# A change to a kernel

A Trainium2 kernel in raw Bass. Each change is traced through the code before it is run; then its result is given, and at the end why.

## The inputs

The reference program's inputs, by name, type and shape:

~~~text
x: float32 [4, 256, 128]
ctx_1024: float32 [4, 512, 128]
g_xattn: float32 [2]
g_ffn: float32 [2]
L0_xattn_scale_factor: float32 [1]
L0_xattn_dropout_p: float32 [1]
L0_ffn_clip_x: float32 [1]
L0_ffn_clip_down: float32 [1]
L0_ffn_w_gate: float32 [352, 128]
L0_ffn_w_up: float32 [352, 128]
L0_ffn_w_down: float32 [128, 352]
L1_xattn_w_sim: float32 [384]
L1_xattn_b_sim: float32 [1]
L1_xattn_W_qv: float32 [512, 128]
L1_xattn_b_qv: float32 [128]
L1_ffn_ln_gamma: float32 [128]
L1_ffn_ln_beta: float32 [128]
L1_ffn_Wr: float32 [8, 128]
L1_ffn_W12: float32 [8, 1024, 128]
L1_ffn_W3: float32 [8, 128, 512]
~~~

## The kernel

This version passes the check below. Parts that the changes do not touch are left out, as marked.

~~~python
from contextlib import ExitStack
import numpy as np
import concourse.bass as bass
from concourse import mybir
F32 = mybir.dt.float32
F32R = mybir.dt.float32r
F16 = mybir.dt.float16
U32 = mybir.dt.uint32
ALU = mybir.AluOpType
ACT = mybir.ActivationFunctionType
X = mybir.AxisListType.X
P = 128
NB = 4
NT = 8
TPB = NT // NB
NJ = 4
KEYS = NJ * P
TOK = NT * P
HALF = TOK // 2
GT = NT // 2
FI = 352
FC = [(0, 128), (128, 128), (256, 96)]
NE = 8
FF = 512
NF = FF // P
WP = 2 * FF // NF
TOPK = 2
CAP = -(-(-(-TOK * TOPK * 5 // 4)) // NE)
SC = [(0, 128), (128, 128), (256, CAP - 256)]
NC = len(SC)
WS = NC * P
WR = 3
XG = 4
EPS = 1e-5
LOG_EXP = "natural_log_exp_and_others"
QMAX = 127.0
MAGIC = 1.5 * 2.0 ** 23
CLAMP = 10000.0
TOK_BIAS = 2048.0
C_W1, C_W2, C_W3, C_GAMMA, C_BETA = 0, 1, 2, 3, 4
C_GATES = 5
C_CLIPS = 9
C_BSIM = 11
C_WR = 12
C_BQV = C_WR + NE
N_SMALL = C_BQV + P
K_ID, K_ONES, K_EXP = 0, P, 2 * P
K_MAGIC, K_NMAGIC = (K_EXP + NT * NE + k for k in range(2))
N_C32 = K_NMAGIC + 1
H_ID, H_TRI, H_ONES, H_SLOT, H_TOK = 0, P, 2 * P, 3 * P, 3 * P + WS
N_C16 = H_TOK + NT * NE
def build(nc, x, ctx_keys, ctx_T, small, w_gate, w_up, w_down, w_qv, w12_T, w3_T, c32_in, c16_in, out):
# ... lines 53 to 56 left out
    z_rows = nc.dram_tensor("z_rows", (TOK, P), F32, kind="Internal").ap()
    z_tok = z_rows.rearrange("(i p) d -> p i d", p=P)
    with ExitStack() as stack:
        def sb(name, shape, dt=F32):
            return stack.enter_context(nc.sbuf_tensor(name, shape, dt))
        def sem(name):
            return stack.enter_context(nc.semaphore(name))
        bank = [stack.enter_context(nc.psum_tensor(f"bank{n}", [P, HALF], F32)) for n in range(8)]
# ... lines 65 to 68 left out
        sm = sb("sm", [P, N_SMALL])
# ... lines 70 to 82 left out
        eps_col, eps2_col = eps_cols[:, 0:1], eps_cols[:, 1:2]
        tg = sb("tg", [P, 4])
# ... lines 85 to 108 left out
        zT = {k: sb(f"zT_{k}", [P, NT, P]) for k in "ac"}
# ... lines 110 to 115 left out
        gsum = sb("gsum", [P, NT])
# ... lines 117 to 147 left out
        hqT, xb, ehT = tqc, tq, x0
# ... lines 149 to 158 left out
        ytmp = dtmp
        x3 = x3_wt[:, 0:NT * P].rearrange("p (i d) -> p i d", d=P)
        def rt(name, *shape, dt=F32):
            return sb(name, [P, *shape], dt)
# ... lines 163 to 188 left out
        ehT_last, gsum_ready = sem("ehT_last"), sem("gsum_ready")
# ... lines 190 to 197 left out
        zT_ready = {k: sem(f"zTr_{k}") for k in "acn"}
# ... lines 199 to 209 left out
        lqT_ready, c_psum, cb_ready, hqT_ready, ehT_ready, xb_ready = (
            sem(n) for n in ("lqT_ready", "c_psum", "cb_ready", "hqT_ready", "ehT_ready", "xb_ready"))
        mbest_ready, mT_psum, nM_ready, nMB_psum, pm_ready, pw_ready, hb_psum, weff_ready = (
            sem(n) for n in ("mbest_ready", "mT_psum", "nM_ready", "nMB_psum", "pm_ready", "pw_ready", "hb_psum",
                             "weff_ready"))
        proj_ready, x3_ready, logits_psum, ls_ready, ex_ready, mask_ready, rank_psum = (
            sem(n) for n in ("proj_ready", "x3_ready", "logits_psum", "ls_ready", "ex_ready", "mask_ready",
                             "rank_psum"))
# ... lines 218 to 226 left out
        KST_BANK = (7, 5, 7, 6)
        ROW_BANK = (6, 4, 3, 2)
        ENC_BANK = (5, 4, 5, 5)
        SMALL, PROJ = bank[6], bank[7]
        OWN = (SMALL, SMALL, PROJ, PROJ)
        TH_DVE, TH_ACT, TH_POOL = (1,), (0, 3, 4), (2, 5)
        HQ_ORDER = (1, 0, 2, 3, 4, 5)
        SLOT_BANK = (7, 5, 4)
        def y_out(e, c):
            m = SC[c][1]
            if e == NE - 1 and c:
                return bank[5 + c][0:m, 0:P]
            return bank[4 + e % 2][0:m, c * P:(c + 1) * P]
        S_C, S_M, S_H, S_DEN, S_LOG, S_ROW = 0, NT, 2 * NT, 3 * NT, 8 * NT, P
        block = stack.enter_context(nc.Block())
        def wsl(k):
            return slice(k * P, (k + 1) * P) if k < 6 else slice(6 * P, 6 * P + FI)
        @block.sync
        def _(sp):
            sp.dma_start(xs[:, :], scale_rows).then_inc(rows_in, 16)
            sp.dma_start(x0[:, 0:TPB, :], x_tok[:, 0:TPB, :]).then_inc(x_in, 16)
            sp.dma_start(c32[:, :], c32_in).then_inc(c32_in_s, 16)
            sp.dma_start(sm[:, :], small).then_inc(small_in, 16)
            keys_tok = ctx_keys.rearrange("b (j p) d -> p (b j) d", p=P)
            sp.dma_start(keys[:, 0:NJ, :], keys_tok[:, 0:NJ, :]).then_inc(keys_in, 16)
# ... lines 252 to 260 left out
            def load_w12(e):
                if e >= WR:
                    n = e - WR
                    sp.wait_ge(wl_pool, n + 1) if n < 2 else sp.wait_ge(wl_ready, NF * (n - 1))
                sp.dma_start(w12[:, e % WR, :], w12_T[:, e, :]).then_inc(w12_in[e], 16)
            for e in range(NE):
# ... lines 267 to 271 left out
            for b in range(NB):
                tiles = slice(b * TPB, (b + 1) * TPB)
                sp.wait_ge(x3_ready, b + 1)
                sp.dma_start(out_tok[:, tiles, :], x3[:, tiles, :]).then_inc(out_init, 16)
                sp.wait_ge(z_pool["n"], (b + 1) * TPB) if b < NB - 1 else sp.wait_ge(z_ready["n"], TPB)
                sp.dma_start(z_tok[:, tiles, :], z["n"][:, tiles, :]).then_inc(rows_out, 16)
            for e in range(WR + 2, NE):
                load_w12(e)
# ... lines 280 to 282 left out
        def _(pool):
            steps = [0]
            def link(ins):
                steps[0] += 1
                ins.then_inc(pool_step, 1)
                pool.wait_ge(pool_step, steps[0])
            pool.memset(eps_cols[:, 0:1], EPS).then_inc(eps_ready, 1)
            pool.wait_ge(eps_ready, 1)
            pool.memset(eps_cols[:, 1:2], EPS * EPS).then_inc(eps_ready, 1)
            pool.wait_ge(eps_ready, 2)
            for k in (2, 5):
# ... lines 294 to 307 left out
            def pool_normalise(k, b, src):
                pool.wait_ge(rstd_ready[k], b + 1)
                for i in range(b * TPB, (b + 1) * TPB):
                    pool.tensor_scalar(z[k][:, i, :], src[:, i, :], mv[k][:, i, 0:1], rstd[k][:, i:i + 1],
                                       ALU.subtract, ALU.mult).then_inc(z_pool[k], 1)
            def spread_max(k):
                pool.wait_ge(am_ready[k], 1)
                pool.partition_all_reduce(gmx[k][:, :], am1[k][:, :], P, bass.bass_isa.ReduceOp.max)\
                    .then_inc(gmx_ready[k], 1)
# ... lines 317 to 335 left out
            for i in range(NT):
                pool.wait_ge(x2_ready, i // TPB + 1)
                pool.tensor_tensor(xb[:, i, :], x2[:, i, :], tgb[:, :], ALU.add).then_inc(xb_ready, 1)
            for b in range(NB + 1):
                if b < NB - 1:
# ... lines 341 to 346 left out
            def gather(e):
                if e == 0:
                    pool.wait_ge(rows_known, 1)
                if e >= XG:
                    pool.wait_ge(xgT_psum, e - XG + 1)
                for c, (_, m) in enumerate(SC):
                    pool.indirect_dma_start(xg[0:m, e % XG, c, :], None, z_rows,
                                            bass.IndirectOffsetOnAxis(ap=idx_g[0:m, c, e:e + 1], axis=0))\
                        .then_inc(gathered[e % XG], 16)
            def scatter(e):
                if e:
                    pool.wait_ge(added, 16 * len(SC) * e)
                else:
                    pool.wait_ge(slots_ready, 1)
                for c, (_, m) in enumerate(SC):
                    pool.wait_ge(y_ready, NC * e + c + 1)
                    pool.indirect_dma_start(out_rows, bass.IndirectOffsetOnAxis(ap=idx_s[0:m, c, e:e + 1], axis=0),
                                            ye[0:m, e % 2, c, :], None, bounds_check=TOK - 1, oob_is_err=False,
                                            compute_op=ALU.add).then_inc(added, 16)
# ... lines 366 to 375 left out
        def _(act):
            steps = [0]
            def link(ins):
                steps[0] += 1
                ins.then_inc(act_step, 1)
                act.wait_ge(act_step, steps[0])
            def rsqrt_guess(k, lo, hi, n, p=P, scale=1.0, bias=eps_col):
                act.wait_ge(var_ready[k], n)
                link(act.activation(lnv[k][0:p, lo:hi], mv[k][0:p, lo:hi, 1], ACT.Ln, bias=bias[0:p, :], scale=scale))
                act.activation(y0[k][0:p, lo:hi], lnv[k][0:p, lo:hi], ACT.Exp, scale=-0.5)\
                    .then_inc(guess_ready[k], 1)
# ... lines 387 to 391 left out
            act.wait_ge(small_in, 16)
            act.activation(tg[:, :], sm[:, C_GATES:C_GATES + 4], ACT.Tanh).then_inc(tanh_done, 1)
            act.preload_act_table_set(LOG_EXP)
            act.wait_ge(keys_in, 16)
            act.wait_ge(scol_ready, 1)
            for n in range(NJ // 2):
                act.activation(ks[:, n, :], keys[:, n, :], ACT.Copy, scale=scol[:, n:n + 1]).then_inc(ks0_ready, 1)
            def take_ksT(b):
                act.wait_ge(ksT_psum, b + 1)
                act.activation(ksT[:, b, :], bank[KST_BANK[b]][:, :], ACT.Copy).then_inc(ksT_ready, 1)
            rsqrt_guess("a", TPB, NT, 2)
            take_ksT(0)
            act.activation(sg_e[:, :], sm[:, C_CLIPS:C_CLIPS + 2], ACT.Exp, scale=-1.0).then_inc(sigexp_done, 1)
            def softmax_exp(k, i):
                act.wait_ge(max_ready[k], i + 1)
                if i >= 2:
                    act.wait_ge(pT_psum[k], i - 1)
                act.activation(probs[:, i % 2, :], bank[i % 2][:, :], ACT.Exp, bias=nmax[k][:, i:i + 1],
                               accum_out=psum_p[k][:, i:i + 1]).then_inc(exp_ready[k], 1)
            def take_probsT(k, i):
                b, t = divmod(i, TPB)
                act.wait_ge(pT_psum[k], i + 1)
                if b >= 2:
                    act.wait_ge(attn_ready[k], (i - 2 * TPB) + 1 if k == "a" else b - 1)
                act.activation(probsT[:, b % 2, :, t, :], bank[2 + i % 2][:, :].rearrange("p (j t) -> p j t", t=P),
                               ACT.Copy).then_inc(pT_ready[k], 1)
# ... lines 418 to 421 left out
            for i in range(NT):
                b, t = divmod(i, TPB)
                take_probsT("a", i)
                if b and t == 0:
                    rsqrt_guess("f", (b - 1) * TPB, b * TPB, b)
                if i + 2 < NT:
                    softmax_exp("a", i + 2)
                if i == 0:
                    take_ksT(3)
            rsqrt_guess("f", NT - TPB, NT, NB)
            act.wait_ge(wT_psum, 1)
            act.activation(wguT[:, :, :].rearrange("p k m -> p (k m)"), bank[7].bitcast(F16)[:, 0:6 * P], ACT.Copy)\
# ... lines 434 to 441 left out
            act.wait_ge(qs_ready["x"], 1)
            act.activation(tq[:, GT:NT, :], z["f"][:, GT:NT, :], ACT.Identity, bias=magic_col,
                           scale=qinv["x"][:, 0:1]).then_inc(tq_ready, 1)
            act.wait_ge(qT_psum, 1)
            act.activation(qT[:, 0:HALF], bank[0][:, :], ACT.Identity, bias=nmagic_col).then_inc(qT_half0, 1)
            for n in range(6):
                m = FC[n % 3][1]
# ... lines 449 to 451 left out
                act.activation(sil[0:m, n % 3, :], bank[2 + 2 * (n % 3)][0:m, :], ACT.Silu,
                               scale=sgu[0:m, n % 3:n % 3 + 1]).then_inc(sil_ready, 1)
            act.preload_act_table_set(LOG_EXP)
            act.wait_ge(qs_ready["h"], 1)
            for n in TH_ACT:
# ... lines 457 to 459 left out
                act.activation(th[0:m, n % 4, :], h[0:m, c, half * HALF:(half + 1) * HALF], ACT.Identity,
                               bias=magic_col[0:m, :], scale=qinv["h"][0:m, 0:1]).then_inc(th_ready, 1)
            def guess_c(b):
                rsqrt_guess("c", b * TPB, (b + 1) * TPB, b + 1)
            def take_lqT(b):
                act.wait_ge(zT_ready["c"], b + 1)
                act.activation(lqT[:, b * TPB:(b + 1) * TPB, :], zT["c"][:, b * TPB:(b + 1) * TPB, :], ACT.Identity,
                               bias=sm[:, C_W2:C_W2 + 1], scale=sm[:, C_W3:C_W3 + 1]).then_inc(lqT_ready, 1)
            for b in range(2):
                guess_c(b)
            guess_c(2)
            softmax_exp("c", 0)
            softmax_exp("c", 1)
            for i in range(NT + 5):
                b, t = divmod(i, TPB)
                if i < NT:
                    take_probsT("c", i)
                if i + 2 < NT:
                    softmax_exp("c", i + 2)
                if i == 0:
                    guess_c(3)
                if i in (1, 2):
                    take_lqT(i + 1)
                if i < NT and t == 0:
                    act.wait_ge(pm_ready, b + 1)
                    act.activation(pw[:, i:i + TPB], pm[:, i:i + TPB], ACT.Exp, accum_out=pws[:, b:b + 1])\
                        .then_inc(pw_ready, 1)
                if t == 1 and b >= 1 and b - 1 < NB:
                    rsqrt_guess("n", (b - 1) * TPB, b * TPB, b, scale=1.0 + EPS, bias=eps2_col)
                if i < NT and t == 1:
                    act.wait_ge(attn_ready["c"], b + 1)
                    act.activation(hqT[:, b * TPB:(b + 1) * TPB, :].rearrange("p t m -> p (t m)"),
                                   bank[4][:, 0:TPB * P], ACT.Copy).then_inc(hqT_ready, 1)
                if t == 1 and 2 <= b < NB + 2:
                    act.wait_ge(zT_psum["n"], b - 1)
                    act.activation(zT["n"][:, (b - 2) * TPB:(b - 1) * TPB, :].rearrange("p t m -> p (t m)"),
                                   bank[5][:, 0:TPB * P], ACT.Identity,
                                   bias=sm[:, C_BETA:C_BETA + 1], scale=sm[:, C_GAMMA:C_GAMMA + 1])\
                        .then_inc(zT_ready["n"], 1)
            act.wait_ge(ls_ready, 1)
            act.activation(ex[:, :, :], ls[:, :, :], ACT.Exp).then_inc(ex_ready, 1)
            act.preload_act_table(ACT.Silu)
            def take_xgT(e):
                act.wait_ge(xgT_psum, e + 1)
                if e >= 2:
                    act.wait_ge(gu_e, NF * (e - 1))
                act.activation(xhl[:, e % 2, 0, :], bank[6][:, 0:CAP], ACT.Identity,
                               bias=sm[:, C_BETA:C_BETA + 1], scale=sm[:, C_GAMMA:C_GAMMA + 1]).then_inc(xh_ready, 1)
                if e:
                    act.wait_ge(xl_ready, e)
                act.activation(xgT[:, :], bank[6][:, 0:CAP], ACT.Identity,
                               bias=sm[:, C_BETA:C_BETA + 1], scale=sm[:, C_GAMMA:C_GAMMA + 1]).then_inc(xgT_ready, 1)
            def take_y(e, chunks=range(NC)):
                if e >= 2 and 0 in chunks:
                    act.wait_ge(added, 16 * NC * (e - 1))
                for c in chunks:
                    m = SC[c][1]
                    act.wait_ge(y_psum, NC * e + c + 1 if e == NE - 1 else NC * (e + 1))
                    act.activation(ye[0:m, e % 2, c, :], y_out(e, c), ACT.Copy, scale=ws[0:m, c, e:e + 1])\
                        .then_inc(y_ready, 1)
            act.wait_ge(slots_ready, 1)
            take_xgT(0)
            for e in range(NE):
                for c in range(NF):
                    n = NF * e + c
                    act.wait_ge(gu_e, n + 1)
                    if n >= 2:
                        act.wait_ge(h_e, n - 1)
                    act.activation(silu[:, n % 2, :], bank[2 * (n % 2)][:, 0:CAP], ACT.Silu).then_inc(silu_e, 1)
                    if 1 <= e < NE - 1:
                        if c == 0:
                            act.wait_ge(w12_in[e + 1], 16)
                        act.activation(whl[:, (e + 1) % 2, 0, c * WP:(c + 1) * WP],
                                       w12[:, (e + 1) % WR, c * WP:(c + 1) * WP], ACT.Copy).then_inc(wh_ready, 1)
                    if e == 0 and c == 2:
                        take_xgT(1)
                    if 2 <= e < NE - 1 and c < NC:
                        take_y(e - 2, [c])
                if 1 <= e < NE - 1:
# ... lines 539 to 544 left out
        def _(pe):
            def transposes(dst, src, n, dt_ident=ident):
                for k in range(n):
                    ins = pe.transpose(dst(k), src(k), dt_ident)
                return ins
# ... lines 550 to 552 left out
            def turn_rows_a(b):
                pe.wait_ge(z_ready["a"], (b + 1) * TPB)
                if b == 1:
                    pe.wait_ge(scol_ready, 1)
                transposes(lambda t: bank[ROW_BANK[b]][:, t * P:(t + 1) * P],
                           lambda t: z["a"][:, b * TPB + t, :], TPB).then_inc(zT_psum["a"], 1)
            def turn_keys(b):
                if b == 0:
                    pe.wait_ge(ks0_ready, NJ // 2)
                pe.wait_ge(ks_ready, b * NJ + NJ // 2)
                if b == 2:
                    pe.wait_ge(ksT_ready, 1)
                if b == 3:
                    pe.wait_ge(zT_ready["a"], 1)
                transposes(lambda j: bank[KST_BANK[b]][:, j * P:(j + 1) * P], lambda j: ks[:, b * NJ + j, :], NJ)\
                    .then_inc(ksT_psum, 1)
            def scores(k, i, left, right):
                if i >= 2:
                    pe.wait_ge(exp_ready[k], i - 1)
                pe.matmul(bank[i % 2][:, :], left[:, i, :], right[:, i // TPB, :], start=True, stop=True)\
                    .then_inc(scores_ready[k], 1)
            def turn_probs(k, i):
                pe.wait_ge(exp_ready[k], i + 1)
                if i >= 2:
                    pe.wait_ge(pT_ready[k], i - 1)
                transposes(lambda j: bank[2 + i % 2][:, j * P:(j + 1) * P],
                           lambda j: probs[:, i % 2, j * P:(j + 1) * P], NJ).then_inc(pT_psum[k], 1)
            turn_rows_a(0)
            turn_keys(0)
# ... lines 582 to 585 left out
            for i in range(NT + 2):
                if i >= 2:
                    if i < 4:
                        pe.wait_ge(zT_ready["a"], NB)
                    turn_probs("a", i - 2)
                if i < NT:
                    if i % TPB == 0:
                        pe.wait_ge(zT_ready["a"], i // TPB + 1)
                        pe.wait_ge(ksT_ready, i // TPB + 1)
                    scores("a", i, zT["a"], ksT)
                if i in (1, 2):
                    turn_keys(i + 1)
                if i >= 2:
# ... lines 599 to 601 left out
                    if n == 0:
                        pe.wait_ge(zT_ready["a"], 2)
                    if n == 1:
                        pe.wait_ge(ksT_ready, 2)
# ... lines 606 to 610 left out
                    ins.then_inc(attn_ready["a"], 1)
            pe.wait_ge(zT_ready["a"], NB)
            pe.wait_ge(ksT_ready, NB)
            pe.wait_ge(c16_in_s, 16)
            pe.wait_ge(wquant_ready, 1)
            b16 = bank[7].bitcast(F16)
            transposes(lambda k: b16[:, k * P:(k + 1) * P], lambda k: wq16[:, wsl(k)], 6, ident16)\
                .then_inc(wT_psum, 1)
            b16 = bank[6].bitcast(F16)
            for c, (r, m) in enumerate(FC):
                pe.transpose(b16[0:m, c * P:(c + 1) * P], wq16[:, 6 * P + r:6 * P + r + m], ident16)
            pe.wait_ge(wdiag_ready, 1)
            pe.matmul(bank[6][:, 2 * P:3 * P], ones, wdiag[:, :], start=True, stop=True)\
                .then_inc(wT_psum, 1)
            for g in range(2):
                pe.wait_ge(tqc_ready, g + 1)
                transposes(lambda t: bank[g][:, t * P:(t + 1) * P], lambda t: tqc[:, g * GT + t, :], GT)\
                    .then_inc(qT_psum, 1)
            pe.wait_ge(wT_ready, 4)
            for n in range(6):
                c, m, half = n % 3, FC[n % 3][1], n // 3
                pe.wait_ge(qT_half1 if half else qT_half0, 1)
                if n >= 3:
                    pe.wait_ge(h_ready, n - 2)
                rhs = qT[:, half * HALF:(half + 1) * HALF]
                pe.matmul(bank[2 + 2 * (n % 3)][0:m, :], wguT[:, c, 0:m], rhs, start=True, stop=True)\
                    .then_inc(g_ready, 1)
                pe.matmul(bank[3 + 2 * (n % 3)][0:m, :], wguT[:, 3 + c, 0:m], rhs, start=True, stop=True)\
                    .then_inc(gu_ready, 1)
            for i in range(NT):
# ... lines 641 to 645 left out
            def turn_rows_c(b):
                pe.wait_ge(z_ready["c"], (b + 1) * TPB)
                if b >= 2:
                    pe.wait_ge(zT_ready["c"], b)
                transposes(lambda t: bank[ENC_BANK[b]][:, t * P:(t + 1) * P], lambda t: z["c"][:, b * TPB + t, :], TPB)\
                    .then_inc(zT_psum["c"], 1)
            def own_part(b):
                pe.wait_ge(zT_ready["c"], b + 1)
                pe.wait_ge(x2_ready, NB if b >= 2 else 2)
                for i in range(b * TPB, (b + 1) * TPB):
                    ins = pe.matmul(OWN[b][:, S_C + i:S_C + i + 1], zT["c"][:, i, :], sm[:, C_W1:C_W1 + 1],
                                    start=True, stop=True)
                ins.then_inc(c_psum, 1)
            def turn_rows_n(b):
                pe.wait_ge(z_pool["n"], (b + 1) * TPB) if b < NB - 1 else pe.wait_ge(z_ready["n"], TPB)
                if b == 0:
                    pe.wait_ge(zT_ready["c"], NB)
                else:
                    pe.wait_ge(zT_ready["n"], b)
                transposes(lambda t: bank[5][:, t * P:(t + 1) * P], lambda t: z["n"][:, b * TPB + t, :], TPB)\
                    .then_inc(zT_psum["n"], 1)
            def project(b):
                pe.wait_ge(wqv_in, 16)
                if b:
                    pe.wait_ge(x3_ready, b)
                else:
                    pe.wait_ge(x2_ready, NB)
                    pe.wait_ge(cb_ready, NB - 1)
                pe.wait_ge(weff_ready, b + 1)
                for t in range(TPB):
                    pe.matmul(PROJ[:, (TPB + t) * P:(TPB + t + 1) * P], zT["c"][:, b * TPB + t, :],
                              weff[:, b, :], start=True, stop=True)
                pe.wait_ge(hqT_ready, b + 1)
                for t in range(TPB):
                    dst = PROJ[:, t * P:(t + 1) * P]
                    pe.matmul(dst, hqT[:, b * TPB + t, :], wqv[:, 1, :], start=True, stop=False)
                    if t == 0:
                        pe.wait_ge(ehT_last, 1) if b == NB - 1 else pe.wait_ge(ehT_ready, b + 1)
                    ins = pe.matmul(dst, ehT[:, b * TPB + t, :], wqv[:, 2, :], start=False, stop=True)
                ins.then_inc(proj_ready, 1)
            pe.wait_ge(h_ready, 6)
            turn_rows_c(0)
            turn_rows_c(1)
            pe.wait_ge(keysT_in, 16)
            pe.wait_ge(qs_ready["h"], 1)
            for i in range(NT + 5):
                b, t = divmod(i, TPB)
                if i == 0:
                    for n in range(TPB):
                        pe.wait_ge(lqT_ready, 1)
                        scores("c", n, lqT, keysT)
                    own_part(0)
                    own_part(1)
                if i < NT:
                    turn_probs("c", i)
                if i + 2 < NT:
                    pe.wait_ge(lqT_ready, (i + 2) // TPB + 1)
                    scores("c", i + 2, lqT, keysT)
                if i == 0:
                    turn_rows_c(2)
                if t == 0 and b >= 3:
                    n = b - 3
                    pe.wait_ge(weff_ready, min(b, NB))
                    pe.wait_ge(zT_ready["n"], n + 1)
                    for k in range(n * TPB, (n + 1) * TPB):
                        ins = pe.matmul(SMALL[:, S_LOG + k * NE:S_LOG + (k + 1) * NE], zT["n"][:, k, :],
                                        sm[:, C_WR:C_WR + NE], start=True, stop=True)
                    ins.then_inc(logits_psum, 1)
                if i < NT and t == 0:
                    pe.wait_ge(mbest_ready, b + 1)
                    if b:
                        pe.wait_ge(weff_ready, b)
                    pe.transpose(SMALL[0:1, S_ROW:S_ROW + P], mbest[:, b:b + 1], ident).then_inc(mT_psum, 1)
                if i in (1, 2):
                    own_part(i + 1)
                if t == 0 and 1 <= b < NB + 1:
                    project(b - 1)
                if i < NT and t == 0:
                    pe.wait_ge(nM_ready, b + 1)
                    pe.matmul(SMALL[:, S_M + b:S_M + b + 1], ones[0:1, :], nM[:, b:b + 1], start=True, stop=True)\
                        .then_inc(nMB_psum, 1)
                if i < NT and t == 1:
                    pe.wait_ge(pw_ready, b + 1)
                    for n in range(b * TPB, (b + 1) * TPB):
                        pe.matmul(SMALL[:, S_H + b:S_H + b + 1], z["c"][:, n, :], pw[:, n:n + 1],
                                  start=(n % TPB == 0), stop=(n % TPB == TPB - 1))
                    pe.matmul(SMALL[:, S_DEN + b:S_DEN + b + 1], ones, pws[:, b:b + 1], start=True, stop=True)\
                        .then_inc(hb_psum, 1)
                    pe.wait_ge(pT_ready["c"], (b + 1) * TPB)
                    if b == 0:
                        pe.wait_ge(zT_ready["c"], 2)
                    else:
                        pe.wait_ge(hqT_ready, b)
                    for j in range(NJ):
                        ins = pe.matmul(bank[4][:, 0:TPB * P], keys[:, b * NJ + j, :],
                                        probsT[:, b % 2, j, :, :].rearrange("p t m -> p (t m)"),
                                        start=(j == 0), stop=(j == NJ - 1))
                    ins.then_inc(attn_ready["c"], 1)
                if i == 1:
                    turn_rows_c(3)
                if t == 1 and 2 <= b < NB + 2:
                    turn_rows_n(b - 2)
            pe.wait_ge(mask_ready, 1)
            m16 = mask16[:, :, :].rearrange("p i e -> p (i e)")
            pe.wait_ge(exp_ready["c"], NT)
            pe.matmul(bank[0][:, 0:NT * NE], tri16, m16, start=True, stop=False)
            for s in range(1, NT):
                ins = pe.matmul(bank[0][:, s * NE:NT * NE], ones16, m16[:, 0:(NT - s) * NE], start=False,
                                stop=(s == NT - 1))
            ins.then_inc(rank_psum, 1)
            pe.wait_ge(x3_ready, NB)
            pe.wait_ge(zT_ready["n"], NB)
            pe.wait_ge(hqT_ready, NB)
            for n in range(TOPK * NT):
                k, i = divmod(n, NT)
                pe.wait_ge(onehot_ready, n + 1)
                for c in range(NC):
                    ins = pe.matmul(bank[SLOT_BANK[c]][:, 0:3 * NE], onehot[:, k, i, c * P:(c + 1) * P],
                                    vals[:, k, i, :, :].rearrange("p e v -> p (e v)"),
                                    start=(n == 0), stop=(n == TOPK * NT - 1))
            ins.then_inc(slots_psum, 1)
            def turn_rows(e):
                pe.wait_ge(gathered[e % XG], 16 * len(SC) * (e // XG + 1))
                if e:
                    pe.wait_ge(xgT_ready, e)
                else:
                    pe.wait_ge(ls_ready, 1)
                for c, (s, m) in enumerate(SC):
                    ins = pe.transpose(bank[6][:, s:s + m], xg[0:m, e % XG, c, :], ident[0:m, 0:m])
                ins.then_inc(xgT_psum, 1)
            def up(e):
                pe.wait_ge(xh_ready, e + 1)
                pe.wait_ge(wl_pool, e + 1) if e < 2 else pe.wait_ge(wl_ready, NF * (e - 1))
                for c in range(NF):
                    n = NF * e + c
                    if c == 2 and e < NE - 1:
                        turn_rows(e + 1)
                    if n >= 2:
                        pe.wait_ge(h_e, n - 1)
                    gu = [(bank[2 * (n % 2) + u][:, 0:CAP], slice(u * FF + c * P, u * FF + (c + 1) * P))
                          for u in range(2)]
                    for dst, cols in gu:
                        pe.matmul(dst, whl[:, e % 2, 0, cols], xhl[:, e % 2, 0, :], start=True, stop=False)
                        pe.matmul(dst, whl[:, e % 2, 1, cols], xhl[:, e % 2, 0, :], start=False, stop=False)
                    if c == 0:
                        pe.wait_ge(xl_ready, e + 1)
                    for dst, cols in gu:
                        ins = pe.matmul(dst, whl[:, e % 2, 0, cols], xhl[:, e % 2, 1, :], start=False, stop=True)
                    ins.then_inc(gu_e, 1)
            def down(e):
                pe.wait_ge(h_e, NF * (e + 1))
                pe.wait_ge(w3_in[e], 16)
                pe.wait_ge(y_ready, NC * (e - 1)) if e >= 2 else pe.wait_ge(slots_ready, 1)
                if e == NE - 1:
                    pe.wait_ge(xgT_ready, NE)
                for k, (s, m) in enumerate(SC):
                    for c in range(NF):
                        ins = pe.matmul(y_out(e, k), he[:, e % 2, c, s:s + m], w3[:, e, c, :], start=(c == 0),
                                        stop=(c == NF - 1))
                    ins.then_inc(y_psum, 1)
# ... lines 806 to 814 left out
        def _(dve):
            steps = [0]
            def link(ins):
                steps[0] += 1
                ins.then_inc(dve_step, 1)
                dve.wait_ge(dve_step, steps[0])
            def mark(ins):
                steps[0] += 1
                ins.then_inc(dve_step, 1)
                return steps[0]
            def after(step):
                dve.wait_ge(dve_step, step)
            def stats(k, src, lo, hi, p=P):
                for i in range(lo, hi):
                    ins = dve.bn_stats(st[k][0:p, i, :], src(i))
                link(ins)
                for i in range(lo, hi):
                    ins = dve.bn_aggr(mv[k][0:p, i, :], st[k][0:p, i, :])
                ins.then_inc(var_ready[k], 1)
            def refine_rstd(k, lo, hi, n, p=P, pools=False):
                t1, t2, y = (t[k][0:p, lo:hi] for t in (nt1, nt2, y0))
                dve.wait_ge(guess_ready[k], n)
                link(dve.scalar_tensor_tensor(t1, y, -0.5, y, ALU.mult, ALU.mult))
                link(dve.scalar_tensor_tensor(t2, mv[k][0:p, lo:hi, 1], EPS, t1, ALU.add, ALU.mult))
                ins = dve.scalar_tensor_tensor(rstd[k][0:p, lo:hi], t2, 1.5, y, ALU.add, ALU.mult)
                if pools:
                    ins.then_inc(rstd_ready[k], 1)
                else:
                    link(ins)
            def normalise(k, i, src):
                dve.tensor_scalar(z[k][:, i, :], src, mv[k][:, i, 0:1], rstd[k][:, i:i + 1], ALU.subtract, ALU.mult)\
                    .then_inc(z_ready[k], 1)
# ... lines 847 to 860 left out
            def take_zT(k, src, b):
                dve.wait_ge(zT_psum[k], b + 1)
                dve.tensor_copy(zT[k][:, b * TPB:(b + 1) * TPB, :].rearrange("p t m -> p (t m)"),
                                src[:, 0:TPB * P]).then_inc(zT_ready[k], 1)
            take_zT("a", bank[6], 0)
            refine_rstd("a", TPB, NT, 2)
# ... lines 867 to 870 left out
            def row_max(k, i):
                dve.wait_ge(scores_ready[k], i + 1)
                dve.tensor_reduce(nmax[k][:, i:i + 1], bank[i % 2][:, :], X, ALU.max, negate=True)\
                    .then_inc(max_ready[k], 1)
            def weight_scales():
                dve.wait_ge(wf_in, 16 * 7)
                dve.wait_ge(pool_step, 2)
                dve.tensor_reduce(wmax[:, 0:6], wf[:, 0:6 * P].rearrange("p (k m) -> p k m", k=6), X, ALU.max,
                                  apply_absolute_value=True)
                link(dve.tensor_reduce(wmax[:, 6:7], wf[:, wsl(6)], X, ALU.max, apply_absolute_value=True))
                link(dve.tensor_scalar(wsc[:, :], wmax[:, :], 1.0 / QMAX, None, ALU.mult))
                dve.reciprocal(winv[:, :], wsc[:, :]).then_inc(wscale_ready, 1)
            def normalise_f(b):
                refine_rstd("f", b * TPB, (b + 1) * TPB, b + 1, pools=b < NB - 1)
                if b == NB - 1:
                    for i in range(b * TPB, NT):
                        normalise("f", i, x1[:, i, :])
            def largest_f(b):
                dve.wait_ge(z_pool["f"], (b + 1) * TPB) if b < NB - 1 else dve.wait_ge(z_ready["f"], TPB)
                return dve.tensor_reduce(am["x"][:, b:b + 1],
                                         z["f"][:, b * TPB:(b + 1) * TPB, :].rearrange("p t m -> p (t m)"), X, ALU.max,
                                         apply_absolute_value=True)
# ... lines 893 to 922 left out
            def quant_scale(k, n, col):
                dve.tensor_reduce(am1[k][:, :], am[k][:, 0:n], X, ALU.max).then_inc(am_ready[k], 1)
                dve.wait_ge(gmx_ready[k], 1)
                link(dve.tensor_tensor(qs[k][:, :], gmx[k][:, :], sq[:, col:col + 1], ALU.mult))
                dve.reciprocal(qinv[k][:, :], qs[k][:, :]).then_inc(qs_ready[k], 1)
# ... lines 928 to 943 left out
            for n in range(7):
# ... lines 945 to 951 left out
                if n:
                    c, m, half = (n - 1) % 3, FC[(n - 1) % 3][1], (n - 1) // 3
                    dve.wait_ge(h_ready, n)
                    ins = dve.tensor_reduce(am["h"][0:m, n - 1:n], h[0:m, c, half * HALF:(half + 1) * HALF], X,
                                            ALU.max, apply_absolute_value=True)
            link(ins)
            quant_scale("h", 6, 1)
            dve.wait_ge(qs_ready["h"], 1)
            link(dve.tensor_tensor(dscale[:, :], qs["h"][:, :], tg[:, 2:3], ALU.mult))
            dve.wait_ge(wT_ready, 4)
            link(dve.tensor_scalar(wsdD[:, :], wsdB[:, :], dscale[:, 0:1], None, ALU.mult))
            def take_x2(b):
                sl = slice(b * TPB, (b + 1) * TPB)
                dve.wait_ge(down_ready, GT * (b // 2 + 1))
                link(dve.tensor_tensor(dtmp[:, b % 2, :, :],
                                       bank[6 + b // 2][:, b % 2 * TPB * P:(b % 2 + 1) * TPB * P]
                                       .rearrange("p (t m) -> p t m", m=P),
                                       wsdD[:, :].unsqueeze(1).broadcast_to([P, TPB, P]), ALU.mult))
                dve.tensor_tensor(x2[:, sl, :], dtmp[:, b % 2, :, :], x1[:, sl, :], ALU.add).then_inc(x2_ready, 1)
                dve.wait_ge(x2_ready, b + 1)
                stats("c", lambda t: x2[:, t, :], b * TPB, (b + 1) * TPB)
            n = TH_DVE[0]
            link(dve.tensor_scalar(th[:, n, :], h[:, n % 3, 0:HALF], qinv["h"][:, 0:1], MAGIC, ALU.mult, ALU.add))
            steps_hu = []
            for k in range(7):
                if k < 6:
# ... lines 978 to 983 left out
                    steps_hu.append(mark(dve.tensor_scalar(hu[0:m, k % 2, :], th[0:m, n % 4, :], MAGIC + QMAX, -MAGIC,
                                                           ALU.min, ALU.add)))
                if k:
                    n = HQ_ORDER[k - 1]
# ... lines 988 to 993 left out
            take_x2(1)
            def normalise_c(b):
                refine_rstd("c", b * TPB, (b + 1) * TPB, b + 1)
                for i in range(b * TPB, (b + 1) * TPB):
                    normalise("c", i, x2[:, i, :])
            def take_own(b, n):
                dve.wait_ge(c_psum, b + n)
                sl = slice(b * TPB, (b + n) * TPB)
                dve.tensor_scalar(cb[:, sl], OWN[b][:, sl], sm[:, C_BSIM:C_BSIM + 1], None, ALU.add)\
                    .then_inc(cb_ready, 1)
            def best_scores(b):
                sl = slice(b * TPB, (b + 1) * TPB)
                dve.wait_ge(max_ready["c"], (b + 1) * TPB)
                link(dve.scalar_tensor_tensor(mrow[:, sl], nmax["c"][:, sl], -1.0, cb[:, sl], ALU.mult, ALU.add))
                dve.tensor_reduce(mbest[:, b:b + 1], mrow[:, sl], X, ALU.max).then_inc(mbest_ready, 1)
            for b in range(2):
                normalise_c(b)
            for b in range(2):
                dve.wait_ge(zT_psum["c"], b + 1)
                dve.tensor_scalar(lqT[:, b * TPB:(b + 1) * TPB, :].rearrange("p t m -> p (t m)"),
                                  bank[ENC_BANK[b]][:, 0:TPB * P], sm[:, C_W3:C_W3 + 1], sm[:, C_W2:C_W2 + 1],
                                  ALU.mult, ALU.add).then_inc(lqT_ready, 1)
                take_zT("c", bank[ENC_BANK[b]], b)
            take_x2(2)
            row_max("c", 0)
            refine_rstd("c", 2 * TPB, 3 * TPB, 3)
            row_max("c", 1)
            for i in range(2 * TPB, 3 * TPB):
                normalise("c", i, x2[:, i, :])
            take_own(0, 2)
            dve.wait_ge(cb_ready, 1)
            best_scores(0)
            for i in range(NT + 4):
                b, t = divmod(i, TPB)
                if i == 0:
                    take_zT("c", bank[5], 2)
                if i == 2:
                    take_zT("c", bank[5], 3)
                if i == NT:
                    tiles = slice((b - 1) * TPB, b * TPB)
                    dve.wait_ge(hqT_ready, b)
                    dve.tensor_tensor(ehT[:, tiles, :], hqT[:, tiles, :], zT["c"][:, tiles, :], ALU.mult)\
                        .then_inc(ehT_last, 1)
                if t == 1 and 1 <= b < NB + 1:
                    n = b - 1
                    tiles = slice(n * TPB, (n + 1) * TPB)
                    dve.wait_ge(proj_ready, n + 1)
                    dve.wait_ge(xb_ready, (n + 1) * TPB)
                    dve.wait_ge(gsum_ready, n + 1)
                    link(dve.scalar_tensor_tensor(ytmp[:, n % 2, :, :],
                                                  PROJ[:, TPB * P:2 * TPB * P].rearrange("p (t m) -> p t m", m=P),
                                                  tg[:, 1:2], xb[:, tiles, :], ALU.mult, ALU.add))
                    for k in range(TPB):
                        i_ = n * TPB + k
                        ins = dve.scalar_tensor_tensor(x3[:, i_, :], PROJ[:, k * P:(k + 1) * P], gsum[:, i_:i_ + 1],
                                                       ytmp[:, n % 2, k, :], ALU.mult, ALU.add)
                    ins.then_inc(x3_ready, 1)
                    dve.wait_ge(x3_ready, n + 1)
                    stats("n", lambda t: x3[:, t, :], n * TPB, (n + 1) * TPB)
                if i + 2 < NT:
                    row_max("c", i + 2)
                if i in (1, 2):
                    take_own(i + 1, 1)
                if i < NT and t == 1:
                    tiles = slice(b * TPB, (b + 1) * TPB)
                    dve.wait_ge(exp_ready["c"], (b + 1) * TPB)
                    recip = mark(dve.reciprocal(rsum["c"][:, tiles], psum_p["c"][:, tiles]))
                    if b + 1 < NB:
                        dve.wait_ge(cb_ready, b + 1)
                        best_scores(b + 1)
                    after(recip)
                    dve.tensor_scalar(gsum[:, tiles], rsum["c"][:, tiles], tg[:, 1:2], None, ALU.mult)\
                        .then_inc(gsum_ready, 1)
                if i < NT and t == 0:
                    dve.wait_ge(mT_psum, b + 1)
                    dve.tensor_reduce(nM[:, b:b + 1], SMALL[0:1, S_ROW:S_ROW + P], X, ALU.max, negate=True)\
                        .then_inc(nM_ready, 1)
                if i == 0:
                    take_x2(3)
                if i < NT and t == 0:
                    dve.wait_ge(nMB_psum, b + 1)
                    dve.tensor_scalar(pm[:, i:i + TPB], mrow[:, i:i + TPB], SMALL[:, S_M + b:S_M + b + 1], None,
                                      ALU.add).then_inc(pm_ready, 1)
                if i == 0:
                    normalise_c(3)
                if i < NT and t == 1:
                    dve.wait_ge(hb_psum, b + 1)
                    link(dve.reciprocal(rden[:, b:b + 1], SMALL[:, S_DEN + b:S_DEN + b + 1]))
                    link(dve.tensor_tensor(hbar[:, b:b + 1], SMALL[:, S_H + b:S_H + b + 1], rden[:, b:b + 1], ALU.mult))
                    dve.wait_ge(wqv_in, 16)
                    dve.scalar_tensor_tensor(weff[:, b, :], wqv[:, 3, :], hbar[:, b:b + 1], wqv[:, 0, :], ALU.mult,
                                             ALU.add).then_inc(weff_ready, 1)
                if t == 0 and 2 <= b < NB + 2:
                    n = b - 2
                    tiles = slice(n * TPB, (n + 1) * TPB)
                    dve.wait_ge(var_ready["n"], n + 1)
                    link(dve.tensor_scalar(va[:, tiles], mv["n"][:, tiles, 1], 1.0 + EPS, EPS * EPS, ALU.mult, ALU.add))
                    dve.wait_ge(guess_ready["n"], n + 1)
                    y, t1, t2 = y0["n"][:, tiles], nt1["n"][:, tiles], nt2["n"][:, tiles]
                    link(dve.scalar_tensor_tensor(t1, y, -0.5, y, ALU.mult, ALU.mult))
                    link(dve.tensor_tensor(t2, va[:, tiles], t1, ALU.mult))
                    ins = dve.scalar_tensor_tensor(rstd["n"][:, tiles], t2, 1.5, y, ALU.add, ALU.mult)
                    if n < NB - 1:
                        ins.then_inc(rstd_ready["n"], 1)
                    else:
                        link(ins)
                        for k in range(n * TPB, NT):
                            normalise("n", k, x3[:, k, :])
            flat, byk = "p i e -> p (i e)", "p k i e -> p k (i e)"
            def each(t):
                return t[:, :].unsqueeze(2).broadcast_to([P, NT, NE])
            dve.wait_ge(logits_psum, NB)
            link(dve.tensor_scalar(lc[:, :, :].rearrange(flat), SMALL[:, S_LOG:S_LOG + NT * NE], -CLAMP, CLAMP,
                                   ALU.max, ALU.min))
            link(dve.tensor_reduce(lmx[:, :], lc[:, :, :], X, ALU.max))
            dve.tensor_tensor(ls[:, :, :], lc[:, :, :], each(lmx), ALU.subtract).then_inc(ls_ready, 1)
            dve.wait_ge(ls_ready, 1)
            link(dve.scalar_tensor_tensor(cand1[:, :, :], ls[:, :, :], 0.0, expert_rev, ALU.is_equal, ALU.mult))
            link(dve.tensor_reduce(i1[:, :], cand1[:, :, :], X, ALU.max))
            link(dve.tensor_tensor(chosen[:, 0, :, :], expert_rev, each(i1), ALU.is_equal))
# ... lines 1114 to 1135 left out
            link(dve.scalar_tensor_tensor(wgt[:, :, :, :].rearrange(byk), pr[:, :, :].rearrange(flat).unsqueeze(1)
                                          .broadcast_to([P, TOPK, NT * NE]), tg[:, 3:4],
                                          chosen[:, :, :, :].rearrange(byk), ALU.mult, ALU.mult))
            high = mark(dve.tensor_copy(vals[:, :, :, :, 1], wgt[:, :, :, :]))
# ... lines 1140 to 1160 left out
            link(ins)
            dve.tensor_scalar(idx_g[:, :, :], tokf[:, :, :], float(TOK - 1), None, ALU.min).then_inc(rows_known, 1)
            dve.tensor_copy(idx_s[:, :, :], tokf[:, :, :])
            for c in range(NC):
                ins = dve.tensor_reduce(ws[:, c, :], col[c][:, :, 1:3], X, ALU.add)
            ins.then_inc(slots_ready, 1)
            def split_xgT(e):
                dve.wait_ge(xgT_ready, e + 1)
                dve.tensor_tensor(xhl[:, e % 2, 1, :], xgT[:, :], xhl32[:, e % 2, 0, :], ALU.subtract)\
                    .then_inc(xl_ready, 1)
# ... lines 1171 to 1189 left out
def constants():
# ... lines 1191 to 1193 left out
    c32[:, K_EXP:K_EXP + NT * NE] = np.tile(NE - np.arange(NE), NT)
# ... lines 1195 to 1202 left out
def kernel(**inputs):
# ... lines 1204 to 1206 left out
    def column(v):
        return np.broadcast_to(v.reshape(1, -1), (P, v.size))
# ... lines 1209 to 1226 left out
    args = {k: nc.dram_tensor(k, v.shape, mybir.dt.from_np(v.dtype), kind="ExternalInput").ap()
            for k, v in arrays.items()}
    out = nc.dram_tensor("out", a["x"].shape, F32, kind="ExternalOutput").ap()
# ... lines 1230 to 1233 left out
~~~

## The check

Each version is built for the chip and then run in the instruction-level simulator with its race detector on. The run must end, and the outputs must be finite and agree with the reference within bounds. A version can fail by a data race, a semaphore race, a deadlock, NaN or inf, wrong values, a read of memory that it has not written, or a refusal by the build. The simulator fills memory that was never written with NaN and refuses most reads of bytes that still belong to an earlier tile. The race detector takes semaphore waits and drains, with what follows from them, as order. Queue order serves between TensorE's matmuls and transposes, except in the row-tile case below; on another engine it does not order a compute instruction's write after an earlier compute instruction's read, whatever the distance. It also counts as data races, when nothing orders them, two engines on one PSUM bank and 32-partition quadrant, reads included; two matmuls from different row tiles of one tiling mode into one bank and quadrant; and two Pool instructions in which different Q7 cores both read or both write the same 16 partitions, the cores being counted from each operand's start partition. A wait on an engine's compute instruction covers its earlier compute instructions. Most reads of SBUF or PSUM bytes last written under another tensor's name are refused, padding included.

## Change 1, to the kernel above

~~~diff
--- before.py
+++ after.py
@@ -484,8 +484,6 @@
                     act.wait_ge(pm_ready, b + 1)
                     act.activation(pw[:, i:i + TPB], pm[:, i:i + TPB], ACT.Exp, accum_out=pws[:, b:b + 1])\
                         .then_inc(pw_ready, 1)
-                if t == 1 and b >= 1 and b - 1 < NB:
-                    rsqrt_guess("n", (b - 1) * TPB, b * TPB, b, scale=1.0 + EPS, bias=eps2_col)
                 if i < NT and t == 1:
                     act.wait_ge(attn_ready["c"], b + 1)
                     act.activation(hqT[:, b * TPB:(b + 1) * TPB, :].rearrange("p t m -> p (t m)"),
@@ -496,6 +494,8 @@
                                    bank[5][:, 0:TPB * P], ACT.Identity,
                                    bias=sm[:, C_BETA:C_BETA + 1], scale=sm[:, C_GAMMA:C_GAMMA + 1])\
                         .then_inc(zT_ready["n"], 1)
+                if t == 1 and b >= 1 and b - 1 < NB:
+                    rsqrt_guess("n", (b - 1) * TPB, b * TPB, b, scale=1.0 + EPS, bias=eps2_col)
             act.wait_ge(ls_ready, 1)
             act.activation(ex[:, :, :], ls[:, :, :], ACT.Exp).then_inc(ex_ready, 1)
             act.preload_act_table(ACT.Silu)
@@ -683,6 +683,13 @@
                         pe.wait_ge(ehT_last, 1) if b == NB - 1 else pe.wait_ge(ehT_ready, b + 1)
                     ins = pe.matmul(dst, ehT[:, b * TPB + t, :], wqv[:, 2, :], start=False, stop=True)
                 ins.then_inc(proj_ready, 1)
+            def logits(b):
+                pe.wait_ge(pw_ready, NB) if b == 0 else pe.wait_ge(weff_ready, NB)
+                pe.wait_ge(zT_ready["n"], b + 1)
+                for k in range(b * TPB, (b + 1) * TPB):
+                    ins = pe.matmul(SMALL[:, S_LOG + k * NE:S_LOG + (k + 1) * NE], zT["n"][:, k, :],
+                                    sm[:, C_WR:C_WR + NE], start=True, stop=True)
+                ins.then_inc(logits_psum, 1)
             pe.wait_ge(h_ready, 6)
             turn_rows_c(0)
             turn_rows_c(1)
@@ -703,14 +710,6 @@
                     scores("c", i + 2, lqT, keysT)
                 if i == 0:
                     turn_rows_c(2)
-                if t == 0 and b >= 3:
-                    n = b - 3
-                    pe.wait_ge(weff_ready, min(b, NB))
-                    pe.wait_ge(zT_ready["n"], n + 1)
-                    for k in range(n * TPB, (n + 1) * TPB):
-                        ins = pe.matmul(SMALL[:, S_LOG + k * NE:S_LOG + (k + 1) * NE], zT["n"][:, k, :],
-                                        sm[:, C_WR:C_WR + NE], start=True, stop=True)
-                    ins.then_inc(logits_psum, 1)
                 if i < NT and t == 0:
                     pe.wait_ge(mbest_ready, b + 1)
                     if b:
@@ -724,6 +723,8 @@
                     pe.wait_ge(nM_ready, b + 1)
                     pe.matmul(SMALL[:, S_M + b:S_M + b + 1], ones[0:1, :], nM[:, b:b + 1], start=True, stop=True)\
                         .then_inc(nMB_psum, 1)
+                if i == NT - 1:
+                    logits(0)
                 if i < NT and t == 1:
                     pe.wait_ge(pw_ready, b + 1)
                     for n in range(b * TPB, (b + 1) * TPB):
@@ -745,6 +746,9 @@
                     turn_rows_c(3)
                 if t == 1 and 2 <= b < NB + 2:
                     turn_rows_n(b - 2)
+                if t == 1 and b >= NB:
+                    logits(b - 3)
+            logits(NB - 1)
             pe.wait_ge(mask_ready, 1)
             m16 = mask16[:, :, :].rearrange("p i e -> p (i e)")
             pe.wait_ge(exp_ready["c"], NT)
@@ -1034,24 +1038,10 @@
                     dve.wait_ge(hqT_ready, b)
                     dve.tensor_tensor(ehT[:, tiles, :], hqT[:, tiles, :], zT["c"][:, tiles, :], ALU.mult)\
                         .then_inc(ehT_last, 1)
-                if t == 1 and 1 <= b < NB + 1:
-                    n = b - 1
-                    tiles = slice(n * TPB, (n + 1) * TPB)
-                    dve.wait_ge(proj_ready, n + 1)
-                    dve.wait_ge(xb_ready, (n + 1) * TPB)
-                    dve.wait_ge(gsum_ready, n + 1)
-                    link(dve.scalar_tensor_tensor(ytmp[:, n % 2, :, :],
-                                                  PROJ[:, TPB * P:2 * TPB * P].rearrange("p (t m) -> p t m", m=P),
-                                                  tg[:, 1:2], xb[:, tiles, :], ALU.mult, ALU.add))
-                    for k in range(TPB):
-                        i_ = n * TPB + k
-                        ins = dve.scalar_tensor_tensor(x3[:, i_, :], PROJ[:, k * P:(k + 1) * P], gsum[:, i_:i_ + 1],
-                                                       ytmp[:, n % 2, k, :], ALU.mult, ALU.add)
-                    ins.then_inc(x3_ready, 1)
-                    dve.wait_ge(x3_ready, n + 1)
-                    stats("n", lambda t: x3[:, t, :], n * TPB, (n + 1) * TPB)
                 if i + 2 < NT:
                     row_max("c", i + 2)
+                if i == 1:
+                    normalise_c(3)
                 if i in (1, 2):
                     take_own(i + 1, 1)
                 if i < NT and t == 1:
@@ -1074,8 +1064,6 @@
                     dve.wait_ge(nMB_psum, b + 1)
                     dve.tensor_scalar(pm[:, i:i + TPB], mrow[:, i:i + TPB], SMALL[:, S_M + b:S_M + b + 1], None,
                                       ALU.add).then_inc(pm_ready, 1)
-                if i == 0:
-                    normalise_c(3)
                 if i < NT and t == 1:
                     dve.wait_ge(hb_psum, b + 1)
                     link(dve.reciprocal(rden[:, b:b + 1], SMALL[:, S_DEN + b:S_DEN + b + 1]))
@@ -1083,6 +1071,22 @@
                     dve.wait_ge(wqv_in, 16)
                     dve.scalar_tensor_tensor(weff[:, b, :], wqv[:, 3, :], hbar[:, b:b + 1], wqv[:, 0, :], ALU.mult,
                                              ALU.add).then_inc(weff_ready, 1)
+                if t == 1 and 1 <= b < NB + 1:
+                    n = b - 1
+                    tiles = slice(n * TPB, (n + 1) * TPB)
+                    dve.wait_ge(proj_ready, n + 1)
+                    dve.wait_ge(xb_ready, (n + 1) * TPB)
+                    dve.wait_ge(gsum_ready, n + 1)
+                    link(dve.scalar_tensor_tensor(ytmp[:, n % 2, :, :],
+                                                  PROJ[:, TPB * P:2 * TPB * P].rearrange("p (t m) -> p t m", m=P),
+                                                  tg[:, 1:2], xb[:, tiles, :], ALU.mult, ALU.add))
+                    for k in range(TPB):
+                        i_ = n * TPB + k
+                        ins = dve.scalar_tensor_tensor(x3[:, i_, :], PROJ[:, k * P:(k + 1) * P], gsum[:, i_:i_ + 1],
+                                                       ytmp[:, n % 2, k, :], ALU.mult, ALU.add)
+                    ins.then_inc(x3_ready, 1)
+                    dve.wait_ge(x3_ready, n + 1)
+                    stats("n", lambda t: x3[:, t, :], n * TPB, (n + 1) * TPB)
                 if t == 0 and 2 <= b < NB + 2:
                     n = b - 2
                     tiles = slice(n * TPB, (n + 1) * TPB)
~~~

### Trace

1. Hunks in order.
- ACT: `rsqrt_guess("n", ...)` moves behind the `hqT` copy (bank 4) and the `zT["n"]` copy (bank 5) of its trip. It touches `var_ready["n"]`, `guess_ready["n"]`, `lnv`, `y0`.
- ACT, second part: the same two lines arrive there.
- PE: new `logits(b)`, writing `SMALL` (bank 6), columns from `S_LOG`. It waits on `pw_ready` or `weff_ready`, then `zT_ready["n"]`, and increments `logits_psum`.
- PE: the old logits block at even trips goes.
- PE: `logits(0)` at `i == NT - 1`.
- PE: `logits(b - 3)` at odd trips with `b >= NB`, and `logits(NB - 1)` after the loop.
- DVE: the `x3` block leaves the front of odd trips; `normalise_c(3)` arrives at `i == 1`.
- DVE: `normalise_c(3)` leaves `i == 0`.
- DVE: the `x3` block arrives after `weff`. It touches bank 7, `ytmp`, `x3`, `gsum`, `x3_ready`, `var_ready["n"]`.

2. Count of logits calls. NT+5 = 13 trips, i = 0..12. `logits(0)` runs at i=7, `logits(1)` at i=9 (b=4), `logits(2)` at i=11 (b=5). i=12 has t=0 and adds none, then `logits(3)`. That gives four increments, and DVE's `dve.wait_ge(logits_psum, NB)` needs 4. Columns are 64 + 8k for k = 0..7, so 64..127, below `S_ROW` = 128. All 64 columns that `lc` reads are written.

3. Can `logits(0)` hit bank 6 while DVE reads it? DVE reads of it as `SMALL` up to that point: `take_own(0, 2)`, `nM`, `pm`, and the `rden`/`hbar` reads. The latest possible one before PE's i=7 is `pm` at i=6, fourth increment of `pm_ready`. ACT takes `pw_ready` to 4 only after `act.wait_ge(pm_ready, b + 1)` with b=3. `pe.wait_ge(pw_ready, NB)` therefore covers `pm` and the earlier DVE instructions, including `hbar` for b=2 at i=5. PE also waited `weff_ready` 3 at i=6. DVE's next bank 6 read needs `hb_psum` 4, which PE issues after `logits(0)`. PE's writes land in issue order by the Trainium skill's PSUM page. Closed.

4. Can `logits(1)` overlap DVE's `rden`/`hbar` read of b=3? It has `pe.wait_ge(weff_ready, NB)`; the fourth `weff_ready` follows both reads, each linked. `logits(2)` and `logits(3)` carry the same wait. The next DVE read is `lc`, after `logits_psum` 4. PE then reuses bank 6 in `turn_rows(0)`, behind `ls_ready`. Closed.

5. Does `start=True` in logits break an open sum? The PSUM page of the Trainium skill says such a matmul clears the written bits over the whole bank and quadrants. The only accumulating group in bank 6 during this loop is `S_H`, two matmuls with n even then odd. `logits(0)` sits before the first of b=3, and the others sit after the loop body of i=7. None falls between a start and its stop. Project's sums are in bank 7.

6. Does `normalise_c(3)` at i=1 starve anyone? Its guess comes from ACT `guess_c(3)` at i=0, which needs `var_ready["c"]` 4 from `take_x2(3)`, DVE i=0. Before it ACT runs `softmax_exp("c", 2)`, needing the max from DVE i=0, already earlier. DVE at i=1 first takes `row_max("c", 3)`, needing `scores("c", 3)`. PE issues that early in i=1, with `lqT_ready` 2 already set. PE needs `z_ready["c"]` 8 only in `turn_rows_c(3)` at the end of its i=1, after its `hb_psum` and `attn_ready["c"]` increments. Thus DVE's later `hb_psum` wait at i=1 is also met. `take_zT("c", bank[5], 3)` at DVE i=2 follows. `z["c"]` tiles 6 and 7 are read by PE only after that wait. Its inputs `mv["c"]` and `x2` stand behind `guess_ready["c"]` 4 and `x2_ready` 4.

7. The `x3` block at i=3 (n=0). New predecessors on DVE: `row_max` 5, `best_scores(2)`, `gsum` for b=1, `hb_psum` 2, `weff` 1. Does `hb_psum` 2 need x3? PE at i=3 waits `pw_ready` 2 (ACT i=2), `pT_ready["c"]` 4 and `hqT_ready` 1; none rests on x3. `project(1)`, PE i=4, waits `x3_ready` 1, given at DVE i=3. `nM` of i=4 stands after project(1) on PE, and DVE waits for it at i=4, so no ring forms.
At i=5, n=1 needs `proj_ready` 2 from PE i=4. At i=7, n=2 needs `proj_ready` 3 from i=6; at i=9, n=3 needs 4 from i=8, whose `ehT_last` comes at DVE i=8.

8. Bank 7 with the longer-lived project result. After `project(n)` PE writes bank 7 next in `project(n + 1)`, behind `x3_ready` n+1, or in the slots matmuls, behind `x3_ready` NB. `own_part(3)` writes bank 7 at i=2 before `project(0)`, and `project(0)` waits `cb_ready` 3. `own_part(3)` waits `zT_ready["c"]` 4, which covers DVE's `take_own(2, 1)` of i=1. That still precedes the copy. No overlap.

9. `x3` operands. `gsum_ready` n+1 is met by DVE's own ordered increments, and now is already at n+2 for middle trips; a wait on a larger value still covers the slice. `ytmp` slot n%2 was last read by the x3 block of n-2, waited by `x3_ready`. `xb_ready` and `proj_ready` waits moved along. Did a reader of `x3` lean on `weff_ready` or `max_ready`? The printed readers, SP and statistics, use `x3_ready`; Pool's normalising uses `rstd_ready["n"]`, downstream of the statistics, and DVE's own `normalise("n", ...)` of the last batch is downstream of the statistics too.

10. ACT reordering, the likeliest ring. At i=3 there is no `zT["n"]` copy; the guess waits `var_ready["n"]` 1, DVE i=3. At i=5 ACT waits `zT_psum["n"]` 1 before guess 2. That needs PE `turn_rows_n(0)` at i=5, so `z_pool["n"]` 2, so `rstd_ready["n"]` 1 from DVE i=4, which used guess 1 of ACT i=3. At i=7: copy 1 needs rstd of n=1 from DVE i=6, with guess 2 from ACT i=5. At i=9: copy 2 needs DVE i=8 with guess 3 from ACT i=7; then guess 4. At i=11: copy 3 needs DVE i=10 with guess 4. Each guess is always one odd trip ahead. The `hqT` copy now comes earlier and helps Pool and project.

11. Does PE at i=7 close a ring through `logits(0)`? `pw_ready` 4 is ACT i=6, behind ACT i=5's guess 2, behind DVE i=5, whose needs are `hb_psum` 3 and `proj_ready` 2, both issued already. `pm_ready` 4 needs `nMB_psum` 4 of PE i=6. `zT_ready["n"]` 1 is ACT i=5. All lie before PE i=7. At i=9 `logits(1)` needs copy 1 (ACT i=7), at i=11 `logits(2)` copy 2 (ACT i=9), and the last one copy 3 (ACT i=11). Finite progress each time.

12. Pool's lines for `ehT` and the "n" normalising are partly left out. Their printed inputs come in the same trips as before, so nothing in the visible order turns on them.

13. Weighing. No race, ring or count error was found; constants and shapes are unchanged. The riskiest new access is `logits(0)` writing bank 6 at i=7 next to DVE's `pm` read, closed by `pe.wait_ge(pw_ready, NB)`. The forecast is that the version passes, the remaining doubt lying in Pool lines that are left out.

Verdict before the run: it passes the check (chance of passing: 92 in 100).

### Result

The version passed the check.

## Why change 1 passed

A near version failed with a data race:

~~~text
PsumBankConflict: PSUM bank conflict (core 0): PE WRITE(bank6) and the earlier DVE READ(bank6) both use PSUM bank 6, partitions 0-31, and nothing orders them: the earlier instruction is DVE instruction #262 and engine PE is only synchronized with DVE instructions through #257.
Prior Instruction I-2316 : DVE TensorReduce wait:S[mT_psum]>=4 out=[dt.float32@nM_set+3:[[4, 1], [1, 1]]] in=[dt.float32@bank6_set+128:[[512, 1], [1, 128]]] op=AluOpType.max axis=AxisListType.X negate=True  update:S[nM_ready]++1
[cut]
~~~

From that version to this one:

~~~diff
--- before.py
+++ after.py
@@ -684,4 +684,11 @@
                     ins = pe.matmul(dst, ehT[:, b * TPB + t, :], wqv[:, 2, :], start=False, stop=True)
                 ins.then_inc(proj_ready, 1)
+            def logits(b):
+                pe.wait_ge(pw_ready, NB) if b == 0 else pe.wait_ge(weff_ready, NB)
+                pe.wait_ge(zT_ready["n"], b + 1)
+                for k in range(b * TPB, (b + 1) * TPB):
+                    ins = pe.matmul(SMALL[:, S_LOG + k * NE:S_LOG + (k + 1) * NE], zT["n"][:, k, :],
+                                    sm[:, C_WR:C_WR + NE], start=True, stop=True)
+                ins.then_inc(logits_psum, 1)
             pe.wait_ge(h_ready, 6)
             turn_rows_c(0)
@@ -713,16 +720,10 @@
                 if t == 0 and 1 <= b < NB + 1:
                     project(b - 1)
-                if t == 0 and b >= 3:
-                    n = b - 3
-                    pe.wait_ge(weff_ready, min(b, NB))
-                    pe.wait_ge(zT_ready["n"], n + 1)
-                    for k in range(n * TPB, (n + 1) * TPB):
-                        ins = pe.matmul(SMALL[:, S_LOG + k * NE:S_LOG + (k + 1) * NE], zT["n"][:, k, :],
-                                        sm[:, C_WR:C_WR + NE], start=True, stop=True)
-                    ins.then_inc(logits_psum, 1)
                 if i < NT and t == 0:
                     pe.wait_ge(nM_ready, b + 1)
                     pe.matmul(SMALL[:, S_M + b:S_M + b + 1], ones[0:1, :], nM[:, b:b + 1], start=True, stop=True)\
                         .then_inc(nMB_psum, 1)
+                if i == NT - 1:
+                    logits(0)
                 if i < NT and t == 1:
                     pe.wait_ge(pw_ready, b + 1)
@@ -746,4 +747,7 @@
                 if t == 1 and 2 <= b < NB + 2:
                     turn_rows_n(b - 2)
+                if t == 1 and b >= NB:
+                    logits(b - 3)
+            logits(NB - 1)
             pe.wait_ge(mask_ready, 1)
             m16 = mask16[:, :, :].rearrange("p i e -> p (i e)")
~~~

The easiest place to break is bank 6 around `logits(0)`. At i=6 PE transposes `mbest` into `SMALL[0:1, S_ROW:S_ROW + P]`, and DVE reads that row (`nM`), then `S_M + b` (`pm`). This version calls `logits(0)` at i=7, after `pe.wait_ge(nM_ready, b + 1)` with b=3. Its own `pe.wait_ge(pw_ready, NB)` adds the `pm` read, because ACT gives the fourth `pw_ready` only after `pm_ready` 4.

The near version ran its first logits at i=6, behind `mT_psum` 4 but before the `nM_ready` wait, with `pe.wait_ge(weff_ready, min(b, NB))` = 3. The third `weff` comes from DVE i=5, so it covers no DVE read of i=6. The message names exactly that pair: the TensorReduce with `mT_psum>=4` is DVE #262, and PE was ordered only through #257. That fits the last `x3` write of DVE i=5, which PE had waited for as `x3_ready` 2 in `project(2)`: two `bn_stats` and two `bn_aggr` stand between it and the TensorReduce. Columns 64 to 79 and 128 to 255 differ, yet the pair counts: the rule, from the check and the Trainium skill's PSUM page, goes by bank and 32-partition quadrant.

The kernel before the change had the same weak wait, but its block stood ahead of the fourth transpose, before DVE could start that read. The later logits calls wait for `weff_ready` 4, past the last `rden` and `hbar` reads.

On a chip. No chip run of this version is shown, and a pass in the simulator leaves that open.

The trace in hindsight. The forecast was right. Step 3 decided it: it listed the `nM` and `pm` reads and closed them with `pw_ready` 4, and step 4 did so for `weff_ready` 4. Recounted: four `logits_psum` increments, columns 64 to 127, bank 7 behind `x3_ready`, and `guess_ready["n"]` 1 to 4 at ACT i=3, 5, 7, 9, each one odd trip before the copy that needs it. Step 12 rested on left-out Pool lines; the pass settles that doubt for the simulator.

To carry over. When a matmul into a shared PSUM bank moves past a transpose whose result another engine reads from that bank, check that its wait covers that reader in the same trip, even where the columns differ.
